# A change to a kernel

A Trainium2 kernel in raw Bass. Each change is traced through the code before it is run; then its result is given, and at the end why.

## The inputs

From the reference program:

~~~python
kernel_name = 'mk_metaformer_d1_conv_nchw512_r4_4e329b'
~~~

The reference program's inputs, by name, type and shape:

~~~text
x: float32 [4, 128, 32, 32]
L0_conv_w_scale1: float32 [32, 128, 1, 1]
L0_conv_gn1_g: float32 [32]
L0_conv_gn1_b: float32 [32]
L0_conv_w_cata: float32 [9, 32, 3, 3]
L0_conv_w_catb: float32 [9, 32, 3, 3]
L0_conv_w_catc: float32 [9, 32, 3, 3]
L0_conv_w_catd: float32 [9, 32, 3, 3]
L0_conv_w_scale2: float32 [32, 160, 1, 1]
L0_conv_gn2_g: float32 [32]
L0_conv_gn2_b: float32 [32]
L0_conv_w_scale3: float32 [128, 32, 1, 1]
L0_conv_gn3_g: float32 [128]
L0_conv_gn3_b: float32 [128]
L0_ffn_gate_w: float32 [8, 128]
L0_ffn_w1: float32 [8, 512, 128]
L0_ffn_b1: float32 [8, 512]
L0_ffn_w2: float32 [8, 128, 512]
L0_ffn_b2: float32 [8, 128]
~~~

## The kernel

This version passes the check below. Parts that the changes do not touch are left out, as marked.

~~~python
from contextlib import ExitStack
import concourse.bass as bass
import numpy as np
from concourse import mybir
from concourse.alu_op_type import AluOpType as ALU
ACT = mybir.ActivationFunctionType
F32 = mybir.dt.float32
F16 = mybir.dt.float16
I32 = mybir.dt.int32
U32 = mybir.dt.uint32
AX_X = mybir.AxisListType.X
P = 128
B, C, HH, WW = 4, 128, 32, 32
HW = HH * WW
T = B * HW
# ... lines 16 to 21 left out
HALF = HW // 2
RH = HH // 2
PT = HW // P
TT = T // P
E, HID = 8, 512
HC = HID // P
NQ = 2 * TT
STEP = 2 * P
NJ = (2 * T + E * (STEP - 1)) // STEP
HT = TT // 2
KA = -(-(T - E * (STEP - 1)) // STEP)
QA = KA * STEP // P
# ... lines 34 to 40 left out
def _cols():
    at = 0
    for name, n in (("gn", 6), ("w1", CI), ("gate", E), ("wcat", KK * ND * KK), ("w2", 5 * CI),
                    ("w3", C), ("ident", P), ("avg", P), ("group", P), ("fold", 4 * KK), ("iota8", E),
# ... lines 45 to 51 left out
C16 = {"ident": (0, P), "before": (P, 2 * P), "ones": (2 * P, 3 * P), "iota": (3 * P, 4 * P),
       "sel": (4 * P, 4 * P + KK * P), "place": (4 * P + KK * P, 4 * P + KK * P + 2 * TT)}
NC16 = C16["place"][1]
def shape_constants():
    c32 = np.zeros((P, NS - COLS["ident"][0]), np.float32)
# ... lines 57 to 61 left out
    put("avg", 1.0 / C)
    put("group", np.kron(np.eye(C // 4), np.full((4, 4), 0.25)))
    fold = np.zeros((2, P // 2, B * KK))
# ... lines 65 to 71 left out
    c16 = np.zeros((P, NC16), np.float16)
    c16[:, 0:P] = np.eye(P)
    c16[:, P:2 * P] = np.triu(np.ones((P, P)), 1)
    c16[:, 2 * P:3 * P] = 1.0
    c16[:, 3 * P:4 * P] = np.arange(P)
    sel = np.zeros((B, KK, 2, KK, B, CI), np.float16)
# ... lines 78 to 83 left out
def build(nc, x, small, c16, experts, out):
    ctx = ExitStack()
    with ctx:
        def sb(name, shape, dt=F32):
            return ctx.enter_context(nc.sbuf_tensor(name, shape, dt))
        def sem(name):
            return ctx.enter_context(nc.semaphore(name))
        X = sb("X", [P, T])
        prm = sb("prm", [P, NS])
        k16 = sb("k16", [P, NC16], F16)
        SCR = sb("SCR", [P, 2 * TT * C + STEP])
        RG = sb("RG", [P, P + E])
        WC1 = sb("WC1", [P, CI])
        WCS = sb("WCS", [P, 2, KK * ND * KK], F16)
        WCB = sb("WCB", [P, KK, ND, P // 2], F16)
        W2B = sb("W2B", [P, 5, P])
        MV = sb("MV", [P, 4, HW])
        MSQ, VAR, LOG = MV[:, 0, :], MV[:, 1, :], MV[:, 2:4, :]
        Z = sb("Z", [P, HW])
# ... lines 103 to 105 left out
              for i in range(2)]
        HI = [slice(0, P // 2), slice(P // 2, P)]
        LO = HI[::-1]
        XTL = RX[:, 0:TT * (C + E)].rearrange("p (t n) -> p t n", t=TT)
        st = sb("st", [P, 2, 6])
        aff = sb("aff", [P, 16])
        FE = sb("FE", [P, 2, PT * B * KK])
        mx = sb("mx", [P, ND, PT * B])
        FHL = sb("FHL", [P, ND, PT * B * KK, 2], F16)
        FT = sb("FT", [P, ND, HW], F16)
        PRF = sb("PRF", [P, 8 * HW + STEP])
        PR = PRF[:, 0:8 * HW].rearrange("p (a n) -> p a n", a=8)
        DIRECT = MV[:, 0:2, :]
        SUM1, SUM2, RING, OWN = PR[:, 0:2, :], PR[:, 2:4, :], PR[:, 4:7, :], PR[:, 7, :]
        R3 = PR[:, 0:4, :]
        NROW = C
        XN = SCR[:, TT * C:TT * C + TT * NROW].rearrange("p (t n) -> p t n", n=NROW)
# ... lines 123 to 130 stand in the diff
        QB = NQ - QA
        OHQ_A = WCB[:, :, :, :].rearrange("p a b c -> p (a b c)")[:, 0:3 * TT * QA].rearrange(
            "p (m v i q n) -> p m v i q n", v=3, i=NRUN, q=QA, n=RUN)
        ohq_at = B * HW
        raw_at = ohq_at + 2 * TT * QB
        OHQ_B = PRF[:, ohq_at:raw_at].bitcast(F16).rearrange("p (m v i q n) -> p m v i q n", v=2, i=NRUN, q=QB, n=RUN)
        def one_hot_q(buffer, m):
            if buffer is OHQ_A:
                return OHQ_A[:, m, 2, :, :, :]
            n = OHN * QB // 2
            raw = PRF[:, raw_at + m * n:raw_at + (m + 1) * n] if m < 3 else Z[:, 0:n]
            return raw.bitcast(F16).rearrange("p (i q n) -> p i q n", i=NRUN, n=RUN)
        WIDE = RX[:, TT * (C + E):2 * WP * WP].bitcast(F16)
        IOTA_R = WIDE[:, 0:P * RUN].rearrange("p (r n) -> p r n", n=RUN)
        YIN = SCR[:, 0:2 * TT * C].rearrange("p (t j c) -> p t j c", j=2, c=C)
        CMB = PR[:, 0:2, :].rearrange("p s (i n) -> p s i n", n=C)
        OUT = PR[:, 2:4, :]
# ... lines 148 to 171 left out
        GX = RX[:, 0:NR * C].rearrange("p (r n) -> p r n", r=NR)
        YS = RX[:, NR * C:2 * NR * C].rearrange("p (r n) -> p r n", r=NR)
# ... lines 174 to 176 left out
        GY = MV[:, 0, :].rearrange("p (s n) -> p s n", n=C)
        PS = ctx.enter_context(nc.psum_tensor("PS", [P, 8, 512], F32))
        xr = nc.dram_tensor("token_rows", [T, NROW], F32).ap()
        xra = nc.dram_tensor("first_token_rows", [T // 2, NROW], F32).ap()
        yr = nc.dram_tensor("expert_rows", [2 * T, C], F32).ap()
# ... lines 182 to 184 left out
        def k16_(name):
            a, b = C16[name]
            return k16[:, a:b]
        def bank(i, n=512):
            return PS[:, i, 0:n]
        def banks2(i):
            return PS[:, i:i + 2, :].rearrange("p a n -> p (a n)")
# ... lines 192 to 222 left out
        gn3v_done, gn3s_done, gn3a_done = sem("gn3v_done"), sem("gn3s_done"), sem("gn3a_done")
        r3_done, x1_done = sem("r3_done"), [sem(f"x1_done{b}") for b in range(B // 2)]
        late_sums_done = sem("late_sums_done")
        tok_done, tokc_done = sem("tok_done"), sem("tokc_done")
# ... lines 227 to 230 left out
        mask_done, rank_done = sem("mask_done"), sem("rank_done")
# ... lines 232 to 261 left out
        FILTERS_AT = 2 * TOP + 8
        LOGITS_AT = (8, 9, 9, 10, 11, 12, 12, 13, 14)
        FIRST_FILTERS_AFTER = 5
        ACCUMULATE = []
        for n in range(NPR):
            d, kind = n // KK, PLAN[n // KK][n % KK]
            for h in range(2):
                if kind == "E":
                    ACCUMULATE.append((2 * n + 7 + h, d, "D", h))
                if kind == "P":
                    ACCUMULATE.append((2 * n + 3 + h, d, n, h))
                if n % KK == KK - 1:
                    ACCUMULATE.append((2 * n + h + (14 if d < ND - 1 else 4), d, "S", h))
        ACCUMULATE.sort(key=lambda a: a[0])
        def accumulated(d, what):
            return 2 + [a[1:] for a in ACCUMULATE].index((d, what, 1))
        NPAIR = NQ // 2
# ... lines 279 to 287 stand in the diff
                    return STEP * m
                r, rest = m - k, 2 * T - STEP * k
                return STEP * m - max(min((STEP - 1) * f, STEP * r - rest // E * f) for f in range(E))
            if m >= NJ:
                return 2 * T
            return min(with_first(k) for k in range(KA, T // STEP + 1))
        LAST_WRITE = [min(m for m in range(NJ + 1) if complete(m) >= STEP * (k + 1)) for k in range(NPAIR)]
        def turned_out_by(j):
            begun = (j + 8) // 2 if j < NPAIR - 3 else (NPAIR + 4) // 2 + 3 * (j - NPAIR + 4) // 2
            return min(begun, sum(1 for m in LAST_WRITE if m <= j - OLAG))
        def turned_by(j):
            if j < 0:
                return 1
            return min(NPAIR, j + 3) if j > KA - 3 else min(KA, j + 3)
        def part(j, name):
            a, b = WX[name]
            return WE[:, j % NWE, a:b]
        def first_layer(j, c):
            at = (c % 2) * STEP
            return PS[:, 2 + 2 * (j % 2) + c // 2, at:at + STEP]
        IN, OUT_T = PS[:, 0, 0:STEP], PS[:, 1, 0:STEP]
        def second_layer(j):
            return PS[:, 6 if j < KA else 6 + j % 2, 0:STEP]
# ... lines 311 to 313 left out
        def load_outputs(engine, b, h):
            t0 = b * PT + h * PT // 2
            engine.dma_start(YIN[:, t0:t0 + PT // 2, :, :].rearrange("p t c n -> p (t c n)"),
                             yr.rearrange("(p t) n -> p (t n)", t=2 * TT)[:, 2 * t0 * C:2 * (t0 + PT // 2) * C]
# ... lines 318 to 320 left out
        def _(sp):
            sp.dma_start(prm[:, :], small).then_inc(small_in, 16)
            for b in (1, 3):
                sp.dma_start(X[:, b * HW:(b + 1) * HW], x[b]).then_inc(x_in[b], 16)
            def store_rows(b):
                sp.wait_ge(xn_done, PT * (b + 1))
                if b < B // 2:
                    sp.dma_start(xra.rearrange("(p t) n -> p t n", t=HT)[:, b * PT:(b + 1) * PT, :],
# ... lines 329 to 356 left out
            for b in range(B):
                for h in range(2):
                    sp.wait_ge(fin_done, 2 * b + h + 1)
                    sp.dma_start(out[b][:, h * HALF:(h + 1) * HALF],
                                 OUT[:, b % 2, h * HALF:(h + 1) * HALF]).then_inc(out_done[b], 16)
# ... lines 362 to 364 left out
        def _(pool):
# ... lines 366 to 377 left out
            def chain(ins):
                steps[0] += 1
                ins.then_inc(pool_step, 1)
                pool.wait_ge(pool_step, steps[0])
            def token_variance(b):
                s = slice(b * PT, (b + 1) * PT)
# ... lines 384 to 387 left out
                chain(nc.gpsimd.tensor_scalar(ts[:, 0, s], ts[:, 0, s], C / 4.0, None, ALU.mult))
                chain(nc.gpsimd.tensor_tensor(ts[:, 1, s], ve, vo, ALU.add))
                chain(nc.gpsimd.tensor_tensor(ts[:, 1, s], ts[:, 1, s], ts[:, 0, s], ALU.add))
                nc.gpsimd.tensor_scalar(ts[:, 1, s], ts[:, 1, s], 1.0 / C, LN_T_EPS, ALU.mult,
# ... lines 392 to 397 left out
            nc.gpsimd.tensor_copy(IOTA_R, k16_("iota").unsqueeze(2).to_broadcast([P, P, RUN])).then_inc(wide_done, 1)
# ... lines 399 to 402 left out
            def gather(q):
# ... lines 404 to 406 left out
                nc.gpsimd.indirect_dma_start(GX[:, q % NR, :], None, xra if q < QA else xr, bass.IndirectOffsetOnAxis(
# ... lines 408 to 416 left out
            for q in range(QA):
# ... lines 418 to 424 left out
            for q in range(QA, NQ):
                gather(q)
                if (q - QA) % 2 == 1:
                    scatter(2 * FIRST_SCATTERS + (q - QA) // 2)
            for q in range(2 * FIRST_SCATTERS + (NQ - QA) // 2, NQ):
# ... lines 430 to 441 left out
        def _(act):
# ... lines 443 to 449 left out
            for b in (0, 2):
                act.dma_start(X[:, b * HW:(b + 1) * HW], x[b]).then_inc(x_in[b], 16)
            act.dma_start(k16[:, :], c16).then_inc(c16_in, 16)
            for b in range(B):
                act.wait_ge(x_in[b], 16)
                nc.scalar.activation(XSQ[:, b * HW:(b + 1) * HW], X[:, b * HW:(b + 1) * HW],
                                     ACT.Square).then_inc(xsq_done, 1)
            for h in range(2):
                act.wait_ge(mean_done, h + 1)
                nc.scalar.activation(MSQ[:, h * HALF:(h + 1) * HALF], bank(h), ACT.Square).then_inc(mean2_done, 1)
            for h in range(2):
                act.wait_ge(var_done, h + 1)
                inverse_std(MSQ[:, h * HALF:(h + 1) * HALF], VAR[:, h * HALF:(h + 1) * HALF], std_done)
# ... lines 463 to 467 left out
            for a, b in ROWS_OF:
                inner = (slice(PAD + a, PAD + b), slice(PAD, PAD + WW))
                nc.scalar.activation(XD[(slice(None),) + inner], plane(Z[:, :])[:, a:b, :], ACT.Relu,
# ... lines 471 to 473 left out
            def evacuate_logits(d):
                if d >= 2:
                    act.wait_ge(tlog_done, d - 1)
                for h in range(2):
# ... lines 478 to 481 left out
                    nc.scalar.activation(LOG[:, d % 2, h * HALF:(h + 1) * HALF], PS[:, h, :],
                                         ACT.Copy, scale=1.0 / (SX * SW)).then_inc(log_done, 1)
            def exponential(d):
# ... lines 485 to 487 left out
                nc.scalar.activation(FHL[:, d, :, 0], FE[:, d % 2, :], ACT.Copy).then_inc(fhi_done, 1)
            def evacuate_filters(d):
                parts = [(ft_done, ftc_done, 5, slice(0, HW))]
                if d == 0:
                    parts = [(upper_ft_done, upper_ftc_done, 5, slice(0, HALF)),
                             (ft_done, ftc_done, LOWER_FILTERS_BANK, slice(HALF, HW))]
                for turned_, copied, b, s in parts:
                    act.wait_ge(turned_, d + 1)
                    nc.scalar.activation(FT[0:8 * KK, d, s], PS[0:8 * KK, b, :].bitcast(F16)[:, s], ACT.Copy).then_inc(copied, 1)
# ... lines 497 to 503 left out
            for h in range(2):
                nc.scalar.activation(Y2[:, h * HALF:(h + 1) * HALF], bank(6 + h), ACT.Relu,
                                     bias=aff[:, 5:6], scale=aff[:, 4:5]).then_inc(y2_done, 1)
            last = B - 1
            act.wait_ge(y3_done, 2 * B)
            nc.scalar.activation(R3[:, 2, :], banks2(Y3_BANK[last]), ACT.Copy, scale=1.0 / HW,
                                 accum_out=mv3[:, 0, last:B]).then_inc(last_stats_done, 1)
            nc.scalar.activation(R3[:, 3, :], banks2(Y3_BANK[last]), ACT.Square, scale=HW ** -0.5,
                                 accum_out=mv3[:, 1, last:B]).then_inc(last_stats_done, 1)
            act.wait_ge(gn3v_done, 1)
            inverse_std(mv3[:, 5, :], mv3[:, 4, :], gn3s_done)
            act.wait_ge(gn3a_done, 1)
            def relu3(b, halves):
                if b == B - 1:
                    act.wait_ge(y3_done, 2 * B + 2)
                n = HW // halves
                y3 = banks2(Y3_AGAIN if b == B - 1 else Y3_BANK[b])
                for h in range(halves):
                    nc.scalar.activation(R3[:, b, h * n:(h + 1) * n], y3[:, h * n:(h + 1) * n], ACT.Relu,
                                         bias=mv3[:, 8, b:b + 1], scale=mv3[:, 7, b:b + 1]).then_inc(r3_done, 2 // halves)
            def evacuate_tokens(b, groups=range(PT // 2)):
                for g in (b * PT // 2 + i for i in groups):
                    act.wait_ge(tok_done, g + 1)
                    nc.scalar.activation(XTL[:, 2 * g:2 * g + 2, :].rearrange("p a n -> p (a n)"),
                                         PS[:, TOKEN_BANK[g % 3], 0:2 * (C + E)], ACT.Copy).then_inc(tokc_done, 1)
            def token_scale(b):
                act.wait_ge(tvar_done, b + 1)
                inverse_std(gw[:, 0, b * PT:(b + 1) * PT], ts[:, 1, b * PT:(b + 1) * PT], tstd_done)
            def token_norm(b, tiles=range(PT)):
                act.wait_ge(taff_done, b + 1)
                for t in (b * PT + i for i in tiles):
                    nc.scalar.activation(XN[:, t, 0:C], XTL[:, t, 0:C], ACT.Identity, bias=nb[:, t:t + 1],
                                         scale=rN[:, t:t + 1]).then_inc(xn_done, 1)
            def rows_of_ones(ready, buffer, m):
                act.wait_ge(oh_done, ready)
                nc.scalar.activation(buffer[:, m, 1, :, :, :], one_hot_q(buffer, m), ACT.Copy,
                                     scale=prm_("row")).then_inc(ohp_done, 1)
            relu3(0, 2)
            relu3(1, 2)
# ... lines 543 to 557 stand in the diff
            def turned(k):
                act.wait_ge(xt_done, k + 1)
                nc.scalar.activation(XTA[:, k * STEP:(k + 1) * STEP], IN, ACT.Copy).then_inc(xtc_done, 1)
            def gelu(j):
                act.wait_ge(w_in[j % NWE], 16 * (j // NWE + 1))
                act.wait_ge(h_done, j + 1)
                for c in range(HC):
                    last = nc.scalar.activation(GF[:, j % 2, c * STEP:(c + 1) * STEP], first_layer(j, c),
                                                ACT.Gelu, bias=part(j, "b1")[:, c:c + 1])
                last.then_inc(gelu_done, 1)
            def finish(j):
                act.wait_ge(y_done, j + 1)
                if j == HT * P // STEP:
                    act.wait_ge(late_sums_done, 1)
                nc.scalar.activation(YTA[:, j * STEP:(j + 1) * STEP], second_layer(j), ACT.Identity,
                                     bias=part(j, "b2")).then_inc(yt_done, 1)
            def turned_out(k):
                act.wait_ge(to_done, k + 1)
                nc.scalar.activation(YS[:, 2 * k:2 * k + 2, :].rearrange("p r n -> p (r n)"), OUT_T,
# ... lines 577 to 594 stand in the diff
                    turned(k)
            nc.scalar.preload_act_table_set("natural_log_exp_and_others")
            act.wait_ge(gscale_done, 1)
            nc.scalar.activation(gw[:, 3, :], gw[:, 2, :], ACT.Exp).then_inc(gexp_done, 1)
            act.wait_ge(gscale_done, 2)
            nc.scalar.activation(gw[:, 4, :], gw[:, 4, :], ACT.Ln).then_inc(gexp_done, 1)
            act.wait_ge(gexp_done, 2)
            nc.scalar.activation(gates[:, 0, :], gw[:, 4, :], ACT.Exp, scale=-1.0).then_inc(gates_done, 1)
            act.wait_ge(gates_done, 2)
            for j in range(NR):
                act.wait_ge(y_out[j], 16 * ((NQ - 1 - j) // NR + 1))
            for b in range(B):
                load_outputs(act, b, 1)
            for b in range(B):
                for h in range(2):
                    n = 2 * b + h
                    act.wait_ge(y_in[n], 16)
# ... lines 612 to 614 left out
                    for i in range(PT // 2):
                        t = b * PT + h * PT // 2 + i
                        last = nc.scalar.activation(GY[:, (n % 2) * PT // 2 + i, :], YIN[:, t, 0, :], ACT.Copy,
# ... lines 618 to 620 left out
        def _(dve):
            steps = [0]
            def chain(ins):
                steps[0] += 1
                ins.then_inc(dve_step, 1)
                dve.wait_ge(dve_step, steps[0])
# ... lines 627 to 629 left out
            nc.vector.tensor_copy(RG[:, 0:P], prm_("ident"))
            dve.wait_ge(wmean_done, 1)
            nc.vector.tensor_tensor(WC1[:, :], prm_("w1"), bank(7, CI), ALU.subtract).then_inc(wc_ready, 1)
            nc.vector.tensor_tensor(RG[:, P:P + E], prm_("gate"), PS[:, 7, CI:CI + E], ALU.subtract).then_inc(wc_ready, 1)
# ... lines 634 to 636 left out
            for b in range(B):
                rows = slice(b * CI, (b + 1) * CI)
# ... lines 639 to 646 left out
            for h in range(2):
                s = slice(h * HALF, (h + 1) * HALF)
                dve.wait_ge(mean2_done, h + 1)
                dve.wait_ge(msq_done, h + 1)
                nc.vector.scalar_tensor_tensor(VAR[:, s], bank(4 + h), LN_C_EPS, MSQ[:, s], ALU.add,
                                               ALU.subtract).then_inc(var_done, 1)
            for h in range(2):
                s = slice(h * HALF, (h + 1) * HALF)
                dve.wait_ge(std_done, h + 1)
                dve.wait_ge(u_done, h + 1)
                chain(nc.vector.tensor_tensor(Z[:, s], bank(2 + h), MSQ[:, s], ALU.mult))
# ... lines 658 to 666 left out
            for n, (a, b) in enumerate(ROWS_OF):
                dve.wait_ge(xd_done, n + 1)
                inner = (slice(PAD + a, PAD + b), slice(PAD, PAD + WW))
# ... lines 670 to 676 left out
            def softmax(d, step):
                tl = PS[:, 5, 0:PT * B * KK].rearrange("p (g k) -> p g k", k=KK)
# ... lines 679 to 700 left out
            for n in range(NPR):
# ... lines 702 to 712 left out
                for h in range(2):
# ... lines 714 to 716 left out
                    nc.vector.tensor_tensor(plane(buffer[:, h * HALF:(h + 1) * HALF]),
                                            tap_view(XD, DILS[d], k, h * RH, RH),
                                            plane(bank(FB_BANK[(2 * n + h) % 3])), ALU.mult).then_inc(prod_done, 1)
# ... lines 720 to 722 left out
            for h in range(2):
                dve.wait_ge(acc_done, len(ACCUMULATE) + h)
                chain(nc.vector.bn_stats(st[:, h, :], bank(6 + h)))
# ... lines 726 to 731 left out
            for h in range(2):
                for b in range(B - 1):
                    dve.wait_ge(y3_done, h * B + b + 1)
                    last = nc.vector.bn_stats(st3[:, b, h, :], bank(Y3_BANK[b] + h))
# ... lines 736 to 738 left out
            chain(last)
            m = mv3[:, :, 0:B - 1]
            chain(nc.vector.tensor_tensor(m[:, 2, :], m[:, 0, :], m[:, 0, :], ALU.mult))
            nc.vector.tensor_tensor(m[:, 1, :], m[:, 1, :], m[:, 2, :], ALU.add).then_inc(gs_done, 1)
            flat8 = g8.rearrange("p k n -> p (k n)")
            zeros, sl = g8[:, 5, :], g8[:, 0, :]
            before = flat8[:, 6 * E * TT:7 * E * TT + 1]
            nc.vector.memset(zeros, 0.0).then_inc(zeros_done, 1)
            nc.vector.memset(before[:, 0:1], 0.0).then_inc(zeros_done, 1)
            m = mv3
            means = bank(4, 2 * B).rearrange("p (v b) -> p v b", v=2)
            dve.wait_ge(gm_done, 1)
            chain(nc.vector.tensor_copy(m[:, 2:4, :], means))
            chain(nc.vector.tensor_tensor(m[:, 4, :], m[:, 2, :], m[:, 2, :], ALU.mult))
            nc.vector.scalar_tensor_tensor(m[:, 4, :], m[:, 3, :], GN_EPS, m[:, 4, :], ALU.add,
                                           ALU.subtract).then_inc(gn3v_done, 1)
            dve.wait_ge(gn3s_done, 1)
# ... lines 756 to 766 stand in the diff
                        dve.wait_ge(tokc_done, (b * PT + i) // 2 + 1)
                    last = nc.vector.bn_stats(st4[:, b * PT + i, :], XTL[:, b * PT + i, 0:C])
                if PT - 1 in tiles:
                    last.then_inc(tstat_done, 1)
            token_stats(0)
            token_stats(1, range(PT - 2))
            def te(v):
                return v.rearrange("p (t e) -> p t e", e=E)
            L, eq, code, oh1, oh2 = (te(g8[:, k, :]) for k in range(5))
            def choose(a, b):
                n = b - a
                i8 = prm_("iota8").unsqueeze(1).to_broadcast([P, n, E])
                def wide(v):
                    return v[:, a:b].unsqueeze(2).to_broadcast([P, n, E])
                def largest(L, top, first, onehot):
                    chain(nc.vector.tensor_reduce(top[:, a:b], L, AX_X, ALU.max))
                    chain(nc.vector.tensor_tensor(eq[:, a:b, :], L, wide(top), ALU.is_equal))
# ... lines 784 to 786 left out
                dve.wait_ge(tokc_done, b // 2)
                raw = XTL[:, a:b, C:C + E]
# ... lines 789 to 797 left out
            first_half = lambda v: v.rearrange("p (c t) -> p c t", c=2)[:, :, 0:HT]
# ... lines 799 to 802 left out
            def place(a, b, places, view):
                for c, oh in enumerate((oh1, oh2)):
                    chain(nc.vector.tensor_tensor(code[:, a:b, :], oh[:, a:b, :], by_t(places), ALU.mult))
# ... lines 806 to 809 left out
            def one_hots(ready, buffer, i, m, lo, n):
                s = slice(m * OHN, (m + 1) * OHN)
# ... lines 812 to 818 left out
                dve.wait_ge(oh_done, ready)
                nc.vector.tensor_tensor(buffer[:, i, 0, :, :, :], one_hot_q(buffer, i), wide(k16_("place")[:, s], n),
                                        ALU.mult).then_inc(ohq_done, 1)
            def destinations(half, b, lo, n):
                dve.wait_ge(dest_done, half)
                chain(nc.vector.tensor_copy(dst[:, lo:lo + n], PS[:, b, n:2 * n]))
                chain(nc.vector.scalar_tensor_tensor(dsti[:, 0, lo:lo + n], dst[:, lo:lo + n], float(TT * half), bank(b, n),
                                                     ALU.mult, ALU.add))
                nc.vector.tensor_scalar(dsti[:, 0, lo:lo + n], dsti[:, 0, lo:lo + n], 1, None,
                                        ALU.arith_shift_right).then_inc(gather_ready, 1)
                nc.vector.scalar_tensor_tensor(dsti[:, 1, lo:lo + n], dst[:, lo:lo + n], float(2 * TT), bank(b, n), ALU.mult,
                                               ALU.add).then_inc(scatter_ready, 1)
            choose(0, HT)
            mark(0, HT)
            token_stats(1, range(PT - 2, PT))
            dve.wait_ge(rank_done, 1)
# ... lines 835 to 841 stand in the diff
            chain(nc.vector.tensor_scalar(limit, size, DOWN_TO_STEP, None, ALU.add))
            chain(nc.vector.tensor_scalar(limit, limit, -DOWN_TO_STEP, None, ALU.add))
# ... lines 844 to 850 stand in the diff
            place(0, HT, places, first_half)
            dve.wait_ge(wide_done, 1)
            for i in range(2):
                one_hots(i + 1, OHQ_A, i, 2 * i, 0, QA)
            chain(nc.vector.tensor_scalar(upto, base, 1.0 / STEP, None, ALU.mult))
            passed = ge[:, 0, 0:KA * E].rearrange("p (q e) -> p q e", e=E)
            chain(nc.vector.tensor_tensor(passed, prm_("count")[:, 0:KA].unsqueeze(2).to_broadcast([P, KA, E]),
# ... lines 858 to 864 stand in the diff
            me, ve, mo, vo = (st4[:, s, k] for k in (1, 2, 4, 5))
            dve.wait_ge(tstat_done, B)
            chain(nc.vector.tensor_tensor(ts[:, 0, s], me, mo, ALU.subtract))
            chain(nc.vector.scalar_tensor_tensor(ts[:, 0, s], ts[:, 0, s], C / 4.0, ts[:, 0, s], ALU.mult, ALU.mult))
            chain(nc.vector.tensor_tensor(ts[:, 1, s], ve, vo, ALU.add))
            chain(nc.vector.tensor_tensor(ts[:, 1, s], ts[:, 1, s], ts[:, 0, s], ALU.add))
            nc.vector.tensor_scalar(ts[:, 1, s], ts[:, 1, s], 1.0 / C, LN_T_EPS, ALU.mult, ALU.add).then_inc(tvar_done, 1)
            chain(nc.vector.tensor_tensor(ts[:, 2, s], me, mo, ALU.add))
            dve.wait_ge(tstd_done, B // 2 + 1)
            nc.vector.scalar_tensor_tensor(nb[:, s], ts[:, 2, s], -0.5, rN[:, s], ALU.mult, ALU.mult).then_inc(taff_done, 2)
            choose(HT, TT)
            mark(HT, TT)
            dve.wait_ge(rank_done, 2)
            n = E * TT
            chain(nc.vector.tensor_tensor_scan(before[:, 1:], PS[:, 7, n:2 * n], zeros, 0.0, ALU.add, ALU.max))
            begin, ends = by_e(before[:, :-1])[:, :, 0], by_e(before[:, 1:])[:, :, TT - 1]
# ... lines 881 to 890 left out
            chain(nc.vector.tensor_tensor(sl, before[:, :-1], bank(7, n), ALU.add))
# ... lines 892 to 896 left out
            for m in range(4):
                one_hots(2 + m + 1, OHQ_B, m, m, QA, QB)
# ... lines 899 to 913 left out
            destinations(2, 7, QA, QB)
# ... lines 915 to 930 left out
            dve.wait_ge(tok_done, B * PT // 2)
            for b in range(B // 2, B):
                s = slice(b * HW, (b + 1) * HW)
                nc.vector.tensor_tensor(X[:, s], X[:, s], R3[:, b, :], ALU.add).then_inc(late_sums_done, 1)
# ... lines 935 to 968 left out
            for b in range(B + 1):
# ... lines 970 to 981 left out
                if b >= 1:
# ... lines 983 to 985 left out
                    for h in range(2):
                        dve.wait_ge(ot_done, 2 * c + h + 1)
                        nc.vector.tensor_tensor(OUT[:, c % 2, h * HALF:(h + 1) * HALF], bank(2 * (c % 2) + h),
                                                X[:, c * HW + h * HALF:c * HW + (h + 1) * HALF], ALU.add).then_inc(fin_done, 1)
        @block.tensor
        def _(pe):
            pe.wait_ge(small_in, 16)
            nc.tensor.matmul(bank(7, CI + E), prm_("avg"), prm[:, COLS["w1"][0]:COLS["gate"][1]],
                             start=True, stop=True).then_inc(wmean_done, 1)
            def per_image(first_bank, lhs, rhs, done, wait=None):
                for h in range(2):
                    for b in range(B):
                        if wait:
                            wait(b)
                        last = nc.tensor.matmul(PS[b * CI:(b + 1) * CI, first_bank + h, :], lhs,
                                                rhs[:, b * HW + h * HALF:b * HW + (h + 1) * HALF], start=True, stop=True)
                    last.then_inc(done, 1)
            per_image(0, prm_("avg")[:, 0:CI], X, mean_done, lambda b: pe.wait_ge(x_in[b], 16))
            per_image(4, prm_("avg")[:, 0:CI], XSQ, msq_done, lambda b: pe.wait_ge(xsq_done, b + 1))
            pe.wait_ge(wc_ready, 1)
            per_image(2, WC1[:, :], X, u_done)
            def keep_busy(n, b):
                for _ in range(n):
                    nc.tensor.matmul(bank(b), k16_("ident"), k16_("sel")[:, 0:HALF], start=True, stop=True)
            def logits(d, tap):
                if tap == 0 and d >= 1:
                    pe.wait_ge(log_done, 2 * d)
                for h in range(2):
                    for i, t in enumerate(XP):
                        last = nc.tensor.matmul(PS[i * (P // 2):(i + 1) * (P // 2), h, :], WCB[:, tap, d, :],
# ... lines 1016 to 1018 left out
            def turn_logits(d, i):
# ... lines 1020 to 1023 left out
                last = nc.tensor.matmul(PS[:, 5, i * B * KK:(i + 1) * B * KK], LOG[:, d % 2, i * P:(i + 1) * P],
# ... lines 1025 to 1027 left out
            def turn_filters(d):
                pe.wait_ge(fhl_done, d + 1)
                w = 2 * B * KK
                for i in range(PT):
                    b = LOWER_FILTERS_BANK if d == 0 and i >= PT // 2 else 5
                    last = nc.tensor.transpose(PS[0:w, b, i * (P // 2):(i + 1) * (P // 2)].bitcast(F16),
                                               FHL[:, d, :, :].rearrange("p a b -> p (a b)")[:, i * w:(i + 1) * w],
                                               k16_("ident"))
# ... lines 1036 to 1038 left out
            def spread(g):
# ... lines 1040 to 1047 left out
                nc.tensor.matmul(bank(FB_BANK[g % 3]), k16_("sel")[0:8 * KK, k * P:(k + 1) * P],
                                 FT[0:8 * KK, d, h * HALF:(h + 1) * HALF], start=True, stop=True).then_inc(fb_done, 1)
            def accumulate(d, what, h):
# ... lines 1051 to 1059 left out
                nc.tensor.matmul(bank(6 + h), W2B[:, 1 + d, :], source[:, h * HALF:(h + 1) * HALF], start=False,
                                 stop=(d, what, h) == [a[1:] for a in ACCUMULATE if a[3] == h][-1]).then_inc(acc_done, 1)
            pe.wait_ge(c16_in, 16)
            keep_busy(30, 6)
            pe.wait_ge(wcb_ready, 2 * B)
            for h in range(2):
                for tap in range(KK):
                    for i, t in enumerate(XP):
                        if tap == 0:
                            pe.wait_ge(xl_done, 2 * h + i + 1)
                        last = nc.tensor.matmul(PS[i * (P // 2):(i + 1) * (P // 2), h, :], WCB[:, tap, 0, :],
# ... lines 1071 to 1076 left out
            for h in range(2):
                last = nc.tensor.matmul(bank(6 + h), W2B[:, 0, :], tap_view(XD, 1, KK // 2, h * RH, RH),
# ... lines 1079 to 1083 left out
                    turn_filters(0)
            for g in range(ACCUMULATE[-1][0] + 1):
                if g < 2 * NPR:
                    spread(g)
                for at, d, what, h in ACCUMULATE:
                    if at == g:
                        accumulate(d, what, h)
                d, at = divmod(g, 2 * KK)
                if d + 1 < ND and at < PT:
                    turn_logits(d + 1, at)
                if d + 1 < ND and at == FILTERS_AT:
                    turn_filters(d + 1)
                for tap in range(KK):
                    if d + 2 < ND and LOGITS_AT[tap] == at:
                        logits(d + 2, tap)
            keep_busy(12, 5)
            def third_conv(b, h, first):
# ... lines 1101 to 1122 stand in the diff
                pe.wait_ge(y2_done, h + 1)
                for b in range(B):
                    third_conv(b, h, Y3_BANK[b])
            pe.wait_ge(last_stats_done, 2)
# ... lines 1127 to 1148 stand in the diff
                for n in range(OHN):
                    last = nc.tensor.matmul(out_, OHR[:, m, n // RUN, :, n % RUN], buffer[:, i, 0:2, n // RUN, :, n % RUN],
                                            start=(first and n == 0), stop=(last_ and n == OHN - 1))
# ... lines 1152 to 1159 stand in the diff
                nc.tensor.matmul(bank(7, E * TT), k16_("before"), mask, start=True, stop=True)
                nc.tensor.matmul(PS[:, 7, E * TT:2 * E * TT], k16_("ones"), mask, start=True, stop=True).then_inc(rank_done, 1)
            def turn_in(k):
                if k >= 1:
                    pe.wait_ge(xtc_done, k)
                for i in range(2):
                    q = 2 * k + i
                    pe.wait_ge(g_in[q % NR], 16 * (q // NR + 1))
                    last = nc.tensor.transpose(IN[:, i * P:(i + 1) * P], GX[:, q % NR, :], prm_("ident"))
                last.then_inc(xt_done, 1)
            def hidden(j):
                pe.wait_ge(w_in[j % NWE], 16 * (j // NWE + 1))
                pe.wait_ge(xtc_done, min(j + 1, NPAIR))
                if j < KA:
                    columns = XTA[:, j * STEP:(j + 1) * STEP]
                else:
                    columns = XTA[:, bass.ds(column(mybir.EngineType.PE, j), STEP)]
# ... lines 1177 to 1180 left out
            def output(j):
                pe.wait_ge(gelu_done, j + 1)
                if j == KA:
                    pe.wait_ge(scatter_ready, 2)
                if j >= 1:
                    pe.wait_ge(yt_done, j if j < KA else j - 1)
                for c in range(HC):
                    last = nc.tensor.matmul(second_layer(j), part(j, "w2")[:, c * C:(c + 1) * C],
                                            GF[:, j % 2, c * STEP:(c + 1) * STEP], start=(c == 0), stop=(c == HC - 1))
                last.then_inc(y_done, 1)
            def turn_out(k):
                pe.wait_ge(yt_done, LAST_WRITE[k])
                if k >= 1:
                    pe.wait_ge(ys_done, k)
                for i in range(2):
                    q = 2 * k + i
                    last = nc.tensor.transpose(OUT_T[:, i * P:(i + 1) * P], YTA[:, q * P:(q + 1) * P], prm_("ident"))
# ... lines 1198 to 1211 stand in the diff
                for k in out[:-1]:
                    turn_out(k)
                if j >= OLAG:
                    output(j - OLAG)
                for k in out[-1:]:
                    turn_out(k)
                for m in ONE_HOTS_AT.get(j, ()):
                    one_hot(2 + m + 1, OHQ_B, m, m, bank(7, 2 * QB), m == 0, m == 3)
                if j < NJ:
                    for k in range(turned_by(j - 1), turned_by(j)):
                        turn_in(k)
            for k in range(turned_out_by(NJ + OLAG - 1), NPAIR):
                turn_out(k)
            for b in range(B):
                if b >= 2:
                    pe.wait_ge(fin_done, 2 * (b - 1))
                for h in range(2):
                    pe.wait_ge(comb_done, 2 * b + h + 1)
                    for i in range(PT // 2):
                        if i == PT // 2 - 1:
                            pe.wait_ge(comb4_done, 2 * b + h + 1)
                        last = nc.tensor.transpose(PS[:, 2 * (b % 2) + h, i * P:(i + 1) * P],
                                                   CMB[:, b % 2, h * PT // 2 + i, :], prm_("ident"))
                    last.then_inc(ot_done, 1)
def kernel(**inputs):
# ... lines 1237 to 1243 left out
    small = np.concatenate([
        col(a["conv_gn1_g"], B), col(a["conv_gn1_b"], B), col(a["conv_gn2_g"], B), col(a["conv_gn2_b"], B),
        col(a["conv_gn3_g"], 1), col(a["conv_gn3_b"], 1),
        a["conv_w_scale1"].reshape(CI, C).T, a["ffn_gate_w"].T,
        rep(wcat.reshape(CI, -1)),
        rep(a["conv_w_scale2"].reshape(CI, 5, CI).transpose(2, 1, 0).reshape(CI, -1)),
        rep(a["conv_w_scale3"].reshape(C, CI).T),
        c32], 1)
    arrays = {
        "x": a["x"].reshape(B, C, HW), "small": small, "c16": c16,
        "experts": np.concatenate([
            a["ffn_w1"].transpose(2, 0, 1),
            a["ffn_w2"].reshape(E, C, HC, P).transpose(3, 0, 2, 1).reshape(P, E, HID),
            a["ffn_b1"].reshape(E, HC, P).transpose(2, 0, 1),
            a["ffn_b2"].T.reshape(C, E, 1)], 2),
# ... lines 1259 to 1262 left out
    out = nc.dram_tensor("out", [B, C, HW], F32, kind="ExternalOutput").ap()
    build(nc, out=out, **aps)
    r = _run(nc, [arrays], core_ids=[0])
    return r.results[0]["out"].reshape(B, C, HH, WW)
~~~

## The check

Each version is built for the chip and then run in the instruction-level simulator with its race detector on. The run must end, and the outputs must be finite and agree with the reference within bounds. A version can fail by a data race, a semaphore race, a deadlock, NaN or inf, wrong values, a read of memory that it has not written, or a refusal by the build. The simulator fills memory that was never written with NaN and refuses most reads of bytes that still belong to an earlier tile.

## Change 1, to the kernel above

~~~diff
--- before.py
+++ after.py
@@ -123,8 +123,9 @@
         XSQ = PR[:, 0:T // HW, :].rearrange("p a n -> p (a n)")
         Y2 = Z
         Y3_BANK = (0, 2, 6, 4)
-        Y3_AGAIN = 0
-        TOKEN_BANK = (5, 2, 3)
+        Y3_AGAIN = 2
+        TOKEN_BANK = (5, 4, 0, 1)
+        AHEAD = 2
         OHN, RUN = 16, 4
         NRUN = OHN // RUN
         OHR = sb("OHR", [P, 2 * TT * P], F16)[:, :].rearrange("p (m i r n) -> p m i r n", i=NRUN, r=P, n=RUN)
@@ -279,9 +280,9 @@
         OLAG = 1
         FIRST_OUT = 4
         FIRST_SCATTERS = 2
-        ONES_AT = {2: (0,), 3: (1, 2, 3)}
-        ONE_HOTS_AT = {3: (0,)}
-        ONE_HOTS_EARLY_AT = {4: (1, 2, 3)}
+        ONES_AT = {3: (0, 1), 4: (2, 3)}
+        ONE_HOTS_EARLY_AT = {4: (0, 1)}
+        ONE_HOTS_AT = {4: (2, 3)}
         def complete(m):
             def with_first(k):
                 if m <= k:
@@ -543,15 +544,17 @@
             evacuate_tokens(0)
             evacuate_tokens(1)
             relu3(2, 1)
+            token_scale(0)
+            token_norm(0)
+            evacuate_tokens(2, range(2))
             relu3(3, 1)
-            evacuate_tokens(2, range(2))
-            for b in range(B // 2):
-                token_scale(b)
-                token_norm(b)
-                evacuate_tokens(2, range(2 + b, 3 + b))
-            evacuate_tokens(3)
+            token_scale(1)
+            evacuate_tokens(2, range(2, 3))
+            token_norm(1)
             for m in range(2):
                 rows_of_ones(m + 1, OHQ_A, m)
+            evacuate_tokens(2, range(3, PT // 2))
+            evacuate_tokens(3)
             act.wait_ge(tvar_done, B // 2 + 1)
             inverse_std(gw[:, 0, HT:TT], ts[:, 1, HT:TT], tstd_done)
             nc.scalar.preload_act_table_set("gelu_and_others")
@@ -577,18 +580,22 @@
                                      ACT.Copy).then_inc(ys_done, 1)
             for b in range(B // 2):
                 act.wait_ge(rows_out[b], 16)
-            token_norm(2)
             turned(0)
-            token_norm(3)
+            token_norm(2, range(PT // 2))
             for j in range(NJ):
+                if j == 0:
+                    for k in range(turned_by(-1), turned_by(0)):
+                        turned(k)
                 gelu(j)
+                if j < 3:
+                    token_norm(2 + (j + 1) // 2, range((j + 1) % 2 * PT // 2, ((j + 1) % 2 + 1) * PT // 2))
                 if 1 <= j <= KA:
                     finish(j - 1)
                 for k in range(min(FIRST_OUT, turned_out_by(j - 1)), min(FIRST_OUT, turned_out_by(j))):
                     turned_out(k)
                 for m in ONES_AT.get(j, ()):
                     rows_of_ones(2 + m + 1, OHQ_B, m)
-                for k in range(turned_by(j - 1), turned_by(j)):
+                for k in range(turned_by(j - 1), turned_by(j) if j else 1):
                     if k == NPAIR // 2:
                         for b in range(B // 2, B):
                             act.wait_ge(rows_out[b], 16)
@@ -756,11 +763,12 @@
             chain(nc.vector.tensor_scalar(m[:, 7, :], m[:, 5, :], gn[:, 4:5], None, ALU.mult))
             chain(nc.vector.tensor_tensor(m[:, 8, :], m[:, 7, :], m[:, 2, :], ALU.mult))
             nc.vector.tensor_scalar(m[:, 8, :], m[:, 8, :], -1.0, gn[:, 5:6], ALU.mult, ALU.add).then_inc(gn3a_done, 1)
-            for b in range(2):
-                for h in range(2):
-                    s = slice(b * HW + h * HALF, b * HW + (h + 1) * HALF)
-                    dve.wait_ge(r3_done, 2 * b + h + 1)
-                    nc.vector.tensor_tensor(X[:, s], X[:, s], R3[:, b, h * HALF:(h + 1) * HALF], ALU.add).then_inc(x1_done[b], 1)
+            for b, h in ((0, 1), (1, 0), (1, 1), (0, 0)):
+                s = slice(b * HW + h * HALF, b * HW + (h + 1) * HALF)
+                dve.wait_ge(r3_done, 2 * b + h + 1)
+                if (b, h) == (0, 0):
+                    dve.wait_ge(tok_done, AHEAD)
+                nc.vector.tensor_tensor(X[:, s], X[:, s], R3[:, b, h * HALF:(h + 1) * HALF], ALU.add).then_inc(x1_done[b], 1)
             def token_stats(b, tiles=range(PT)):
                 for i in tiles:
                     if i % 2 == 0:
@@ -835,7 +843,7 @@
             dve.wait_ge(zeros_done, 2)
             n = E * HT
             counted = before[:, 0:n + 1]
-            chain(nc.vector.tensor_tensor_scan(counted[:, 1:], PS[:, 1, n:2 * n], zeros[:, 0:n], 0.0, ALU.add, ALU.max))
+            chain(nc.vector.tensor_tensor_scan(counted[:, 1:], PS[:, 6, n:2 * n], zeros[:, 0:n], 0.0, ALU.add, ALU.max))
             begin, ends = by_e(counted[:, :-1])[:, :, 0], by_e(counted[:, 1:])[:, :, HT - 1]
             places = sl[:, 0:n]
             chain(nc.vector.scalar_tensor_tensor(size, ends, -0.5 * (STEP - 1), begin, ALU.add, ALU.subtract))
@@ -844,7 +852,7 @@
             chain(nc.vector.tensor_tensor_scan(base, limit, limit, 0.0, ALU.add, ALU.max))
             chain(nc.vector.tensor_tensor(edge, begin, limit, ALU.add))
             chain(nc.vector.tensor_tensor(shift, base, edge, ALU.subtract))
-            chain(nc.vector.tensor_tensor(places, counted[:, :-1], PS[:, 1, 0:n], ALU.add))
+            chain(nc.vector.tensor_tensor(places, counted[:, :-1], PS[:, 6, 0:n], ALU.add))
             chain(nc.vector.tensor_tensor(by_e(over[:, 0:n]), by_e(places), edge.unsqueeze(2).to_broadcast([P, E, HT]), ALU.is_ge))
             chain(nc.vector.scalar_tensor_tensor(places, over[:, 0:n], float(4 * T), places, ALU.mult, ALU.add))
             chain(nc.vector.tensor_tensor(by_e(places), by_e(places), shift.unsqueeze(2).to_broadcast([P, E, HT]), ALU.add))
@@ -858,7 +866,7 @@
                                           upto.unsqueeze(1).to_broadcast([P, KA, E]), ALU.is_gt))
             chain(nc.vector.tensor_reduce(at[:, 1, 0:KA], passed, AX_X, ALU.add))
             nc.vector.tensor_copy(ati[:, 0, 0:KA], at[:, 1, 0:KA]).then_inc(first_steps_done, 1)
-            destinations(1, 4, 0, QA)
+            destinations(1, 7, 0, QA)
             token_stats(2)
             token_stats(3)
             s = slice(HT, TT)
@@ -1101,22 +1109,31 @@
                 rows = slice(b * CI, (b + 1) * CI)
                 nc.tensor.matmul(bank(first + h), prm_("w3")[rows, :], Y2[rows, h * HALF:(h + 1) * HALF],
                                  start=True, stop=True).then_inc(y3_done, 1)
+            def token_bank(g, i):
+                return PS[:, TOKEN_BANK[g % 4], i * (C + E):(i + 1) * (C + E)]
+            def tokens_of_input(g, stop):
+                for i in range(2):
+                    last = nc.tensor.matmul(token_bank(g, i), X[:, (2 * g + i) * P:(2 * g + i + 1) * P], RG[:, :],
+                                            start=(stop or i == 0), stop=stop)
+                return last
             def tokens(b, groups=range(PT // 2)):
                 for g in (b * PT // 2 + i for i in groups):
-                    if b < B // 2:
-                        pe.wait_ge(x1_done[b], 1 if g % (PT // 2) < PT // 4 else 2)
+                    summed = AHEAD <= g < HT // 2
+                    if summed:
+                        pe.wait_ge(x1_done[b], 1 if b == 0 or g % (PT // 2) < PT // 4 else 2)
                     else:
-                        pe.wait_ge(r3_done, 2 * (b + 1))
-                    if g == 1:
-                        pe.wait_ge(r3_done, 4)
-                    if g >= 3:
-                        pe.wait_ge(tokc_done, g - 2)
-                    for i in range(2):
-                        t = 2 * g + i
-                        to = PS[:, TOKEN_BANK[g % 3], i * (C + E):(i + 1) * (C + E)]
-                        last = nc.tensor.matmul(to, X[:, t * P:(t + 1) * P], RG[:, :], start=True, stop=(b < B // 2))
-                        if b >= B // 2:
-                            last = nc.tensor.matmul(to, R3[:, b, t % PT * P:(t % PT + 1) * P], RG[:, :], start=False, stop=True)
+                        pe.wait_ge(r3_done, 1 if g < AHEAD else 2 * (b + 1))
+                    if g == AHEAD:
+                        pe.wait_ge(r3_done, 2)
+                    if g >= 4:
+                        pe.wait_ge(tokc_done, g - 3)
+                    if g >= AHEAD:
+                        last = tokens_of_input(g, summed)
+                    if not summed:
+                        for i in range(2):
+                            t = (2 * g + i) % PT
+                            last = nc.tensor.matmul(token_bank(g, i), R3[:, b, t * P:(t + 1) * P], RG[:, :],
+                                                    start=False, stop=(i == 1))
                     last.then_inc(tok_done, 1)
             pe.wait_ge(prod_done, 2 * NPR)
             for h in range(2):
@@ -1127,22 +1144,24 @@
             keep_busy(3, 5)
             pe.wait_ge(gs_done, 1)
             nc.tensor.matmul(bank(4, 2 * B), prm_("group"), mv3[:, 0:2, :], start=True, stop=True).then_inc(gm_done, 1)
-            keep_busy(6, 5)
+            keep_busy(4, 5)
+            tokens_of_input(0, False)
+            pe.wait_ge(gn3v_done, 1)
+            tokens_of_input(1, False)
             tokens(0)
             tokens(1)
-            pe.wait_ge(r3_done, 2)
+            pe.wait_ge(r3_done, 4)
             for h in range(2):
                 third_conv(B - 1, h, Y3_AGAIN)
             def first_ranks():
                 half = mask16[:, 0:HT * E].rearrange("p (t e) -> p e t", e=E)
                 pe.wait_ge(mask_done, 1)
-                nc.tensor.matmul(bank(1, E * HT), k16_("before"), half, start=True, stop=True)
-                nc.tensor.matmul(PS[:, 1, E * HT:2 * E * HT], k16_("ones"), half, start=True, stop=True).then_inc(rank_done, 1)
+                nc.tensor.matmul(bank(6, E * HT), k16_("before"), half, start=True, stop=True)
+                nc.tensor.matmul(PS[:, 6, E * HT:2 * E * HT], k16_("ones"), half, start=True, stop=True).then_inc(rank_done, 1)
             tokens(2, range(3))
-            pe.wait_ge(r3_done, 2 * B)
             first_ranks()
             tokens(2, range(3, PT // 2))
-            tokens(3)
+            tokens(3, range(2))
             def one_hot(ready, buffer, i, m, out_, first, last_):
                 for done in (ohp_done, ohr_done, ohq_done):
                     pe.wait_ge(done, ready)
@@ -1152,8 +1171,9 @@
                 if last_:
                     last.then_inc(dest_done, 1)
             for i in range(2):
-                one_hot(i + 1, OHQ_A, i, 2 * i, bank(4, 2 * QA), i == 0, i == 1)
-            keep_busy(12, 7)
+                one_hot(i + 1, OHQ_A, i, 2 * i, bank(7, 2 * QA), i == 0, i == 1)
+            tokens(3, range(2, PT // 2))
+            keep_busy(6, 6)
             def ranks():
                 pe.wait_ge(mask_done, 2)
                 mask = mask16[:, :].rearrange("p (t e) -> p e t", e=E)
@@ -1198,14 +1218,15 @@
                 last.then_inc(to_done, 1)
             pe.wait_ge(pad_done, 1)
             pe.wait_ge(scatter_ready, 1)
+            pe.wait_ge(tokc_done, B * PT // 2)
             turn_in(0)
             for j in range(NJ + OLAG):
                 if j == KA:
                     pe.wait_ge(steps_done, 2)
-                if j == 0:
-                    ranks()
                 if j < NJ:
                     hidden(j)
+                if j == 1:
+                    ranks()
                 for m in ONE_HOTS_EARLY_AT.get(j, ()):
                     one_hot(2 + m + 1, OHQ_B, m, m, bank(7, 2 * QB), m == 0, m == 3)
                 out = range(turned_out_by(j - 1), turned_out_by(j))
~~~

### Trace

1. Hunks in order:
- Constants: `Y3_AGAIN` 0→2, `TOKEN_BANK` = (5,4,0,1), `AHEAD = 2`.
- `ONES_AT`, `ONE_HOTS_AT` and `ONE_HOTS_EARLY_AT` shift to steps 3 and 4.
- ACT prologue: relu3, token_scale/norm, evacuations and `rows_of_ones` are reordered (r3_done, tokc_done, xn_done, ohp_done).
- ACT loop: `turned(1)`, `turned(2)` before `gelu(0)`; token_norm of images 2 and 3 spread over j=0..2.
- DVE: input sums in order (0,1),(1,0),(1,1),(0,0), the last behind `tok_done` 2.
- DVE: first ranks read from bank 6 instead of 1 (two hunks); first destinations from bank 7 instead of 4.
- PE: `tokens` split in two; groups 0 and 1 accumulate X then R3.
- PE: keep_busy counts, early input tokens, waits, first_ranks in bank 6, one_hot in bank 7, tokens(3) split.
- PE: `tokc_done` 16 before `turn_in(0)`; `ranks()` moves from before hidden(0) to after hidden(1).

2. Numbers: T=4096, PT=8, TT=32, HT=16, STEP=256, KA=9, QA=18, NJ=39, QB=46, NPAIR=32. One token group is 2·136 = 272 fp32, inside a 512-column bank.

3. Banks 5 and 4 at the early input tokens. PE has waited `last_stats_done` 2, so ACT has left banks 4 and 5. The group-mean matmul writes bank 4; DVE copies `means` through `chain` before `gn3v_done`. `tokens_of_input(0, False)` uses bank 5, where only PE's own keep_busy wrote. `pe.wait_ge(gn3v_done, 1)` precedes group 1 in bank 4. Closed.

4. Do the accumulation flags lose a half? With stop False, i=0 has start=True and i=1 start=False. The Trainium skill's PSUM page says first_mm clears the whole 2 KiB bank's bits over the written quadrants, and a later matmul without it overwrites where bits are clear. So i=1 overwrites columns 136..271. The R3 matmuls then add to both halves, since both sets of bits are set, and nothing starts in bank 5 or 4 in between. A second start would have cleared i=0's bits; `start=(stop or i == 0)` avoids it. Summed groups start per half with nothing left to add. The single stop comes on the last R3 matmul; that page gives last_mm no effect. Values are right.

5. Groups 0 and 1 read R3 tiles 0..3, the first half of image 0, after `r3_done` ≥ 1, which `relu3(0, 2)` gives after that half. Group 2 waits `x1_done[0]` ≥ 1: the first DVE sum is now (0,1), tiles 4..7, exactly groups 2 and 3. Group 4 waits `x1_done[1]` 1, which is (1,0), tiles 8..11; group 6 waits 2. Closed.

6. Can DVE overwrite X half (0,0) while PE reads it raw? DVE waits `tok_done` ≥ AHEAD=2. That increment sits on group 1's last R3 matmul, after all four raw input matmuls, and matmuls complete in program order. Groups 0 and 1 wait for no x1_done, so there is no cycle. No PE wait for `x1_done[0]` 2 remains; the later reader is DVE's own final add. Between them stand many `chain` waits on later DVE instructions in a strict FIFO engine, so the write is complete.

7. Token bank rotation. g=2 in bank 0 and g=3 in bank 1 overwrite Y3 of image 0; `r3_done` 2 is waited. g≥4 waits `tokc_done` g-3: g=4 waits 1 (group 0 left bank 5), g=9 waits 6, g=15 waits 12 (group 11 left bank 1). Correct for four slots. Y3_AGAIN banks 2,3 held image 1, and PE waits `r3_done` 4 first.

8. Bank 6 for first_ranks: image 2's Y3 is in 6,7. The removed `r3_done` 2B wait is replaced by `tokens(2)` waiting `r3_done` 6, which `relu3(2, 1)` reaches after reading both banks. Bank 7 for one_hot is covered the same way. `keep_busy(6, 6)` could hit DVE's reads of bank 6, but one_hot waited `ohq_done` 2, after the chained scan and the chained `places` add. Closed.

9. Bank 7 for ranks: `destinations(1, 7, 0, QA)` reads it; `scatter_ready` 1 on its last reader is waited before turn_in(0). OHQ_B's one_hot reuses bank 7 after `ohq_done` 3, behind the chained `sl` add that reads it. Output stays in bank 6 until j=9. Hidden(0) uses 2,3 after `r3_done` 8; hidden(1) uses 4,5, and IN is 0, OUT_T 1: all freed by `tokc_done` 16.

10. Does the prologue cycle? ACT evacuates groups 0..7, does relu3(2), scale/norm(0), groups 8 and 9, relu3(3), scale(1), group 10, norm(1), rows_of_ones ×2, group 11, groups 12..15. PE: groups 8..10 need tokc 5..7; first_ranks needs mask 1, for which DVE needs tokc 8; group 11 needs tokc 8; groups 12 and 13 need tokc 9 and 10 and relu3(3). relu3(3) needs only third_conv, issued before group 8. scale(1) needs statistics of groups 0..7. one_hot needs rows_of_ones, whose ACT predecessors need only up to group 10. Group 14 needs tokc 11, already made; 15 needs 12. Closes without a cycle on the printed lines.

11. ACT loop start. turned_by(-1)=1, turned_by(0)=3, so turned(1) and turned(2) come before gelu(0). PE at j=0 does hidden(0), waiting xtc 1, then turn_in(1) (xtc 1) and turn_in(2) (xtc 2); no gelu is needed. The later loop at j=0 is range(1, 1), so nothing repeats. Next, j=1 gives turned(3) and PE turn_in(3). Matches.

12. token_norm pieces: before the loop image 2 tiles 0..3; j=0 image 2 tiles 4..7; j=1 image 3 tiles 0..3; j=2 image 3 tiles 4..7. All 16 once. YS may overlap XTL, and ACT's first turned_out(0) falls at j=2, where turned_out_by goes 0→1. The norms in the loop read tiles 20 to 31 of XTL, from column 2720 of RX up, and YS ends before column 2 * NR * C = 2048, so they share nothing. Rows are needed only at k=16 (`rows_out`), much later.

13. Does SP or Pool wait for xn_done 24 or 32 ahead of something j=0..2 needs, such as `w_in`? The SP lines after `store_rows` and the gather waits are left out. Nothing printed shows such an order, but deferring the norms behind gelu makes it the open risk.

14. ranks at j=1 waits mask_done 2, needing tokc 16, already met. One-hots: ACT j=3 yields ohp 3,4 after gelu(3) and finish(2); PE at j=4 waits 3,4 before output(3). ACT j=4 needs y_done 4 and to_done 3, both issued by PE before `ONE_HOTS_AT` waits ohp 5,6. DVE's rank_done 2 comes at PE j=1, ahead of those. No cycle. m==0 starts and m==3 stops, in order.

15. Weighing: every moved bank has a matching wait, and every printed wait is reachable. The riskiest new access is DVE's write of X half (0,0) against PE's early raw reads, closed by `dve.wait_ge(tok_done, AHEAD)`. The remaining doubt is a deadlock through left-out SP or Pool waits on xn_done. The forecast is that it passes.

Verdict before the run: it passes the check (chance of passing: 77 in 100).

### Result

The version failed with a data race.

~~~text
PsumBankConflict: PSUM bank conflict (core 0): Activation READ(PS) and the earlier PE WRITE(PS) both use PSUM bank 5, partitions 0-31, and nothing orders them: the earlier instruction is PE instruction #401 and engine Activation is only synchronized with PE instructions through #399.
Prior Instruction I-3421 :  PE Matmult out=[dt.float32@PS_set+2696:[[4096, 128], [1, 136]]] in=[dt.float32@RG_set:[[136, 128], [1, 136]], dt.float32@X_set+1152:[[4096, 128], [1, 128]]] start_tensor_calc=True stop_tensor_calc=True tile_size=(128, 128) tile_position=(0, 0)  update:S[tok_done]++1
Current Instruction I-1215 : ACT Activation wait:S[tok_done]>=4 out=[dt.float32@RX_set+816:[[6272, 128], [1, 272]]] in=[dt.float32@PS_set+2560:[[4096, 128], [1, 272]], 0, 1, 0] func=ActivationFunctionType.Copy  update:S[tokc_done]++1
~~~

## Trying a fix

The Activation read starts at PS+2560, bank 5, waits `tok_done` >= 4 and writes RX+816 = 6·136, so it evacuates group 3. The PE write at PS+2696 is bank 5, column 136, and reads X+1152, tile 9: group 4, i=1. PE places groups by `TOKEN_BANK[g % 4]`, so group 3 is in bank 1 and group 4 in bank 5. The unchanged line in `evacuate_tokens` still says `g % 3`, which sends group 3 to bank 5. Group 4 waits only `tokc_done` 1, as four slots require, and nothing orders it against that read. The four-entry tuple set this off; trace step 7 checked only the writer. From group 3 on, most reads would also take the wrong group. The reader must use the same modulus. Delaying PE would leave wrong data. No other printed line indexes `TOKEN_BANK` modulo 3.

~~~diff
--- before.py
+++ after.py
@@ -527,5 +527,5 @@
                     act.wait_ge(tok_done, g + 1)
                     nc.scalar.activation(XTL[:, 2 * g:2 * g + 2, :].rearrange("p a n -> p (a n)"),
-                                         PS[:, TOKEN_BANK[g % 3], 0:2 * (C + E)], ACT.Copy).then_inc(tokc_done, 1)
+                                         PS[:, TOKEN_BANK[g % 4], 0:2 * (C + E)], ACT.Copy).then_inc(tokc_done, 1)
             def token_scale(b):
                 act.wait_ge(tvar_done, b + 1)
~~~

Group 3 is now read from bank 1, and bank 5 is read for groups 0, 4, 8 and 12, each after its own `tok_done`. PE's wait for `tokc_done` g-3 covers the previous user of every bank. The patch adds no wait and no space, so it brings no new cycle. What remains is a second fault hidden behind this one, most likely in left-out waits on `xn_done` around the deferred norms. A pass is likely. Chance of passing: 87 in 100.

The patched version passed the check.

The pass confirms that reader and writer now agree at every group; the patched version was not run on a chip. It cures the fault, adds no wait and gives up nothing of the change. Going back to three slots in the writer would also match, but undo part of it. The try's "Group 4 waits only `tokc_done` 1" is false: it also waits `x1_done[1]` 1, a DVE sum that does not order this read.

## Why change 1 failed

Two engines' accesses to one PSUM bank and quadrant need ordering, by the Trainium skill's PSUM page. That page says overlapping ones raise `PSUM_COLLISION` and can return wrong data, so the fault is real on a chip; wrong groups would be taken even without overlap (not run). Before the change both sides used `g % 3`, and PE's wait for `tokc_done` g-2 protected the slot.

The trace in hindsight. Step 7 went wrong: it assumed that ACT rotated as PE did. `evacuate_tokens` is printed in the kernel, and no hunk touches it. The two indices agree only for groups 0, 1, 2 and 12, 13, 14. "Group 0 left bank 5" is true in itself, but ACT came back to that bank. "Group 11 left bank 1" is false: 11 % 3 = 2, so ACT read bank 0. Step 15's "every moved bank has a matching wait" repeats the error.

Step 3 is also loose: bank 5 was not written by keep_busy alone, since `Y3_BANK[3]` = 4 puts half 1 of image 3 there. The `last_stats_done` wait it quotes still covers that.

Step 12's "Rows are needed only at k=16" is too late. The Pool gathers read the full `xr` from q = QA = 18, which is pair 9, and ACT turns that pair at j=7. The norms end at j=2, so this did no harm.

Step 13's worry about deferred norms and `xn_done` is no fault in simulation: the patched version keeps that order and ended.

To carry over. When a change alters the length or modulus of a PSUM bank rotation, find every use of the bank table, in unchanged code too, and evaluate writer and reader at the first index past the old length before trusting the slot waits.
